# Overlapping the first expert slots with the slot-weight matmuls; re-placed scratch, split order, and rotating expert registers on the tensor engine

A Trainium2 kernel in raw Bass, reviewed for correctness before it was run.

## The reference

~~~python
import numpy as np
import jax
import jax.numpy as jnp
def _softmax(x, axis=-1):
    return jax.nn.softmax(x, axis=axis)
def _gelu(x):
    return jax.nn.gelu(x, approximate=True)
def _silu(x):
    return jax.nn.silu(x)
def _sigmoid(x):
    return jax.nn.sigmoid(x)
def _layernorm(x, axis=-1, eps=1e-05):
    m = jnp.mean(x, axis=axis, keepdims=True)
    v = jnp.var(x, axis=axis, keepdims=True)
    return (x - m) / jnp.sqrt(v + eps)
def _scatter_add(tgt, idx, src, axis=0):
    return tgt.at[idx].add(src)
def _segment_sum(src, seg, n):
    return jax.ops.segment_sum(src, seg, n)
kernel_name = 'mk_xattn_ffn_d1_seqx_r4_2a7713'
def setup_inputs(seed: int=0):
    np.random.seed(seed)
    _w = jnp.asarray
    def _rec_inputs():
        import jax
        import jax.numpy as jnp
        _rk = jax.random.key(seed)
        x = -0.000125 + 0.9999 * jax.random.normal(jax.random.fold_in(_rk, 1), (2, 1024, 256), jnp.float32)
        _lenS = 1024 - jax.random.randint(jax.random.fold_in(_rk, 7), (2,), 0, max(1, 1024 // 4) + 1, jnp.int32)
        _lenS2 = 64 - jax.random.randint(jax.random.fold_in(_rk, 8), (2,), 0, max(1, 64 // 4) + 1, jnp.int32)
        _ctx_1024P = jax.random.normal(jax.random.fold_in(_rk, 11), (2, 16, 256), jnp.float32)
        _ctx_1024c = jax.random.dirichlet(jax.random.fold_in(_rk, 511), 0.3 * jnp.ones((16,), jnp.float32), (2, 64))
        _ctx_1024t = jnp.einsum('bsk,bkd->bsd', _ctx_1024c, _ctx_1024P)
        _ctx_1024t = _ctx_1024t * jax.lax.rsqrt(jnp.mean(jnp.square(_ctx_1024t)) + 1e-12) * 0.953939
        ctx_1024 = -1.52775e-05 + 0.999936 * (_ctx_1024t + 0.3 * jax.random.normal(jax.random.fold_in(_rk, 611), (2, 64, 256), jnp.float32))
        return (x, ctx_1024)
    x, ctx_1024 = _rec_inputs()
    def _L0_xattn_setup():
        import jax, jax.numpy as jnp
        import numpy as np
        B, R, U, D = (16, 512, 512, 256)
        EPS_ATT = 1e-08
        EPS_LN = 1e-06
        key = jax.random.key(seed)
        ks = jax.random.split(key, 6)
        s = 1.0 / np.sqrt(D)
        return {'Q': jax.random.normal(ks[0], (B, R, D), dtype=jnp.float32), 'K': jax.random.normal(ks[1], (B, U, D), dtype=jnp.float32), 'V': jax.random.normal(ks[2], (B, U, D), dtype=jnp.float32), 'W1': jax.random.normal(ks[3], (D, D), dtype=jnp.float32) * s, 'b1': jnp.zeros((D,), dtype=jnp.float32), 'W2': jax.random.normal(ks[4], (D, D), dtype=jnp.float32) * s, 'b2': jnp.zeros((D,), dtype=jnp.float32), 'gamma': jnp.ones((D,), dtype=jnp.float32), 'beta': jnp.zeros((D,), dtype=jnp.float32)}
    _L0_xattn_all = _L0_xattn_setup()
    _L0_xattn_in = {k: v for k, v in _L0_xattn_all.items() if k in ('W1', 'b1', 'W2', 'b2', 'gamma', 'beta')}
    del _L0_xattn_all
    def _L0_ffn_setup():
        import jax, jax.numpy as jnp
        import numpy as np
        B, T, C = (4, 512, 256)
        E, F, K = (8, 512, 2)
        key = jax.random.key(seed)
        k0, k1, k2, k3 = jax.random.split(key, 4)
        s = lambda d: 1.0 / np.sqrt(d)
        x = jax.random.normal(k0, (B, T, C), dtype=jnp.float32)
        Wr = jax.random.normal(k1, (E, C), dtype=jnp.float32) * s(C)
        W1 = jax.random.normal(k2, (E, 2 * F, C), dtype=jnp.float32) * s(C)
        W2 = jax.random.normal(k3, (E, C, F), dtype=jnp.float32) * s(F)
        return {'x': x, 'Wr': Wr, 'W1': W1, 'W2': W2}
    _L0_ffn_all = _L0_ffn_setup()
    _L0_ffn_in = {k: v for k, v in _L0_ffn_all.items() if k in ('Wr', 'W1', 'W2')}
    del _L0_ffn_all
    return {'x': x, 'ctx_1024': ctx_1024, 'L0_xattn_W1': _L0_xattn_in['W1'], 'L0_xattn_b1': _L0_xattn_in['b1'], 'L0_xattn_W2': _L0_xattn_in['W2'], 'L0_xattn_b2': _L0_xattn_in['b2'], 'L0_xattn_gamma': _L0_xattn_in['gamma'], 'L0_xattn_beta': _L0_xattn_in['beta'], 'L0_ffn_Wr': _L0_ffn_in['Wr'], 'L0_ffn_W1': _L0_ffn_in['W1'], 'L0_ffn_W2': _L0_ffn_in['W2']}
def reference(x, ctx_1024, L0_xattn_W1, L0_xattn_b1, L0_xattn_W2, L0_xattn_b2, L0_xattn_gamma, L0_xattn_beta, L0_ffn_Wr, L0_ffn_W1, L0_ffn_W2):
    import jax
    import jax.numpy as jnp
    def _L0_xattn_ref(Q, K, V, W1, b1, W2, b2, gamma, beta):
        import jax, jax.numpy as jnp
        import numpy as np
        B, R, U, D = (16, 512, 512, 256)
        EPS_ATT = 1e-08
        EPS_LN = 1e-06
        d_model = Q.shape[-1]
        scale = jnp.sqrt(jnp.asarray(d_model, jnp.float32) + EPS_ATT)
        scores = jnp.einsum('brd,bud->bru', Q, K) / scale
        att = jax.nn.softmax(scores, axis=-1)
        V_att = jnp.einsum('bru,bud->brd', att, V)
        def layer_norm(x):
            mu = jnp.mean(x, axis=-1, keepdims=True)
            var = jnp.mean(jnp.square(x - mu), axis=-1, keepdims=True)
            return gamma * (x - mu) / jnp.sqrt(var + EPS_LN) + beta
        X = layer_norm(Q + V_att)
        ffn = jnp.maximum(X @ W1 + b1, 0.0) @ W2 + b2
        return layer_norm(ffn + X)
    def _L0_ffn_ref(x, Wr, W1, W2):
        import jax, jax.numpy as jnp
        import numpy as np
        B, T, C = (4, 512, 256)
        E, F, K = (8, 512, 2)
        Bb, Tt, Cc = x.shape
        flat = x.reshape(-1, Cc)
        N = flat.shape[0]
        logits = flat @ Wr.T
        weights, ids = jax.lax.top_k(logits, K)
        weights = jax.nn.softmax(weights, axis=-1)
        rows = jnp.arange(N)[:, None]
        router_weights = jnp.zeros((N, E), dtype=flat.dtype).at[rows, ids].add(weights)
        h = jnp.einsum('nc,efc->nef', flat, W1)
        val, gate = (h[..., :F], h[..., F:])
        act = val * jax.nn.silu(gate)
        expert_outputs = jnp.einsum('nef,ecf->nec', act, W2)
        out = jnp.einsum('nec,ne->nc', expert_outputs, router_weights)
        return out.reshape(Bb, Tt, Cc)
    x = x + _L0_xattn_ref(_layernorm(x, axis=-1), ctx_1024, ctx_1024, L0_xattn_W1, L0_xattn_b1, L0_xattn_W2, L0_xattn_b2, L0_xattn_gamma, L0_xattn_beta)
    x = x + _L0_ffn_ref(_layernorm(x, axis=-1), L0_ffn_Wr, L0_ffn_W1, L0_ffn_W2)
    return x
_drawn_inputs = setup_inputs
def setup_inputs(seed=0):
    import zlib
    import numpy as np
    out = dict(_drawn_inputs(seed))
    spreads = {'L0_xattn_b1': (0.0, 0.1),
     'L0_xattn_b2': (0.0, 0.1),
     'L0_xattn_gamma': (1.0, 0.2),
     'L0_xattn_beta': (0.0, 0.1)}
    factors = {}
    for name, (base, spread) in spreads.items():
        noise = np.random.default_rng([zlib.crc32(name.encode()), seed]).standard_normal(out[name].shape)
        drawn = base * np.exp(spread * noise) if base else spread * noise
        out[name] = jnp.asarray(drawn.astype(out[name].dtype))
    for name, factor in factors.items():
        out[name] = (out[name] * factor).astype(out[name].dtype)
    return out
~~~

## The kernel before

This version passed the check below.

Parts that the change does not touch are left out, as marked.

~~~python
import concourse.bass as bass
from concourse import mybir
from contextlib import ExitStack
def xattn_then_sparse_experts(nc, x, xT, ctx_kv, aW1, aW2, vec_cols, b2, gamma, beta, WrT, eW1, eW2, flat_dram, out):
    f32, f32r, bf16, i32 = mybir.dt.float32, mybir.dt.float32r, mybir.dt.bfloat16, mybir.dt.int32
    ACT = mybir.ActivationFunctionType
    ALU = mybir.AluOpType
    AX = mybir.AxisListType
    P = 128
    N, D = x.shape
    B, U, _ = ctx_kv.shape
    E, _, F2 = eW1.shape
    F = F2 // 2
    KD = D // P
    KF = F // P
    T = N // P
    G = 4
    NG = T // G
    TH = T // B
    TOPK = 2
    Q32 = TOPK * T
    NS = TOPK * T + E - 1
    SCALE = 1.0 / 16.0
    EPS_IN, EPS_LN = 1e-5, 1e-6
# ... lines 25 to 32 left out
    with ctx:
        def sb(name, shape, dt=f32):
            return ctx.enter_context(nc.sbuf_tensor(name, shape, dt))
        def sem(name):
            return ctx.enter_context(nc.semaphore(name))
# ... lines 38 to 97 left out
        pcol = sb("pcol", [P, 3])
        eid = sb("eid", [1, NS], i32)
        slotw = sb("slotw", [P, NS])
        gi = sb("gi", [P, NS], i32)
        si = sb("si", [P, NS], i32)
        both = sb("both", [P, T * E], bf16)
        NX = 4
        free = [0]
        zn_flat = zn[:, :, :].rearrange("p t c -> p (t c)")
        def scratch(*dims):
# ... lines 108 to 113 left out
            if len(dims) == 1:
                return ap
            return ap.rearrange(f"p ({' '.join(names)}) -> p {' '.join(names)}", **dict(zip(names, dims)))
        lg = sb("lg", [P, T, E])
        old_w1 = aw1[:, :, :].rearrange("p k n -> p (k n)")
# ... lines 119 to 125 left out
        dm, ex, den = scratch(T), scratch(T), scratch(T)
        free[0] = NX * D
        ntf, ends, starts = scratch(E), scratch(E), scratch(E)
        tp, nti = scratch(E).bitcast(i32), scratch(E).bitcast(i32)
        posi, hii, loi = (scratch(Q32).bitcast(i32) for _ in range(3))
        pos, lof = scratch(Q32), scratch(Q32)
        ROUND_DOWN = 2 ** 15 - P
        hib = scratch(Q32 // 2).bitcast(bf16)
        wrest = scratch(2, Q32)
        wpart = scratch(3, Q32 // 2).bitcast(bf16)
        old_prob = prob[:, :, :].rearrange("p t u -> p (t u)")
        sval, sk, stok, padg, pads, w01 = (old_prob[:, a * NS:(a + 1) * NS] for a in range(6))
        iota_sq = scratch(NS * Q32 // 2).bitcast(bf16).rearrange("p (s q) -> p s q", s=NS)
        ge = probT[0:1, 0:NS * E].rearrange("p (s e) -> p s e", e=E)
        eidf = probT[0:1, NS * E:NS * E + NS]
        assert free[0] <= 2 * G * D and NS * (E + 1) <= G * P
        ohlo = xt_area[:, :].bitcast(bf16).rearrange("p (q n) -> p q n", q=Q32)
        work_b = work[:, 0:6 * NS * Q32 // 2].bitcast(bf16).rearrange("p (a s q) -> p a s q", a=6, s=NS)
        ohs, whose, weight = work_b[:, 0], work_b[:, 1:3], work_b[:, 3:6]
        at = [0, 0]
        def area(i, n):
            at[i] += n
            return (work, xt_area)[i][:, at[i] - n:at[i]]
        X = zn_flat[:, 0:NX * D].rearrange("p (b c) -> p b c", b=NX)
        XTb = area(0, D).bitcast(bf16).rearrange("p (b k n) -> p b k n", b=2, k=KD)
        S = area(0, 2 * F).rearrange("p (b f) -> p b f", b=2)
        A = area(0, 2 * F).rearrange("p (b f) -> p b f", b=2)
        Y = area(1, 2 * D).rearrange("p (b c) -> p b c", b=2)
        ATb = area(1, F // 2).bitcast(bf16).rearrange("p (k n) -> p k n", k=KF)
        chunks, frees = [], []
        def w1_chunks(e, free_at):
            for k in range(KD):
                chunks.append((w1_v[:, e, k, :], W1h[:, e, k, :], W1l[:, e, k, :]))
                frees.append(free_at)
        def w2_chunk(e, free_at):
            chunks.append((w2_v[:, e, :, :], W2h[:, e, :, :].rearrange("p k c -> p (k c)"),
                           W2l[:, e, :, :].rearrange("p k c -> p (k c)")))
            frees.append(free_at)
        for e in range(E // 2):
            w1_chunks(e, None)
        for g in range(NG):
            w1_chunks(E // 2 + g, ("qu", g))
            if g > 0:
                w2_chunk(2 * g - 2, ("xs", g - 1))
                w2_chunk(2 * g - 1, ("xs", g - 1))
        w2_chunk(E - 2, ("xs", NG - 1))
        w2_chunk(E - 1, ("xs", NG - 1))
        NC = len(chunks)
        DVE_CHUNKS = (10, 12, 13, 14, 16)
        spare = xt_area[:, :].rearrange("p (b f) -> p b f", b=2)
        MORE = 7
        place = [c % 2 if c < MORE else (2, 3, 1, 0)[(c - MORE) % 4] for c in range(NC)]
        LOAD = (((2,), ()), ((3, 4), ()), ((5,), (6, 7, 8)), ((9,), (10,)), ((11, 12, 13, 14, 15), (16,)))
        ROUND = (((), ()), ((1, 2), (3,)), ((4,), (5,)), ((6,), (7,)), ((8, 9), (10, 11, 12, 13, 14, 15)), ((16, 17), ()))
        SPLIT = (((), (1, 2)), ((), (3,)), ((4,), (5,)), ((6,), (7, 8, 9)), ((11,), (15,)))
        def rest(table):
            return range(max(c for two in table for one in two for c in one) + 1, NC)
        def staged(c):
            return stage[:, place[c], :] if place[c] < 2 else spare[:, place[c] - 2, :]
        def uses(c):
            return place[:c + 1].count(place[c])
        def before(c):
            return max((d for d in range(c) if place[d] == place[c]), default=None)
        def split_count(c):
            return sum((d in DVE_CHUNKS) == (c in DVE_CHUNKS) for d in range(c + 1))
        with nc.sbuf_tensor("stage", [P, 2, F2], f32) as stage:
            pass
        XTh, XTl = (sb(name, [P, 2, KD, P], f32r) for name in ("XT_high", "XT_low"))
        ATh, ATl = (sb(name, [P, KF, P], f32r) for name in ("AT_high", "AT_low"))
        bank = [ctx.enter_context(nc.psum_tensor(f"bank{i}", [P, 512], f32)) for i in range(8)]
        psH = [bank[0], bank[1]]
        psS, psPT = bank[2], bank[3]
# ... lines 198 to 200 left out
        psX, psA = bank[6], bank[7]
        psC, psR, psW = bank[2], bank[3], bank[5]
        kv_in, aw_in, vec_in, wr_in = sem("kv_in"), sem("aw_in"), sem("vec_in"), sem("wr_in")
        x_in = [sem(f"x_in{g}") for g in range(NG)]
# ... lines 205 to 242 left out
        def wait_split(eng, c):
            eng.wait_ge(low_dve if c in DVE_CHUNKS else low_pool, split_count(c))
        def wait_place(eng, c):
            if frees[c] is not None:
# ... lines 247 to 258 left out
        def _(sp):
# ... lines 260 to 267 left out
            def load_chunk(c):
# ... lines 269 to 274 left out
                if len(src.shape) == 3:
                    dst = dst.rearrange("p (k c) -> p k c", k=KF)
                sp.dma_start(dst, src).then_inc(stage_in[place[c]], 16)
            def store_x1(g):
                ts = slice(G * g, G * g + G)
# ... lines 280 to 327 left out
        def _(pool):
# ... lines 329 to 341 left out
            def norm(n, g):
                ts = slice(G * g, G * g + G)
                pool.wait_ge(mv_ok[n], G * g + G)
                nc.gpsimd.tensor_tensor(ve[:, n, ts, :], mv[:, n, :, :], epsr[:, 1 if n in (1, 2) else 0, :, :],
                                        ALU.add).then_inc(ve_ok[n], 1)
                pool.wait_ge(ve_ok[n], g + 1)
                nc.gpsimd.tensor_tensor(rstd[:, n, ts], ve[:, n, ts, 1], mhalf[:], ALU.pow).then_inc(rstd_ok[n], 1)
# ... lines 349 to 361 left out
            def x_beta(g):
                pool.wait_ge(q_ok, G * g + G)
                for t in range(G * g, G * g + G):
                    nc.gpsimd.tensor_tensor(xs[:, t, :], xs[:, t, :], betaB[:], ALU.add).then_inc(xb_ok, 1)
            norm(0, 0)
            nc.gpsimd.memset(ones3[:], 1.0).then_inc(ones3_ok, 1)
# ... lines 368 to 418 left out
            for a in range(3):
                nc.gpsimd.tensor_tensor(wpart[:, a, :], w, zero[:, 0:Q32], ALU.add).then_inc(wpart_ok, 1)
                pool.wait_ge(wpart_ok, 2 * a + 1)
                if a < 2:
# ... lines 423 to 426 left out
            for a in range(2):
                nc.gpsimd.tensor_tensor(weight[:, a], ohs, bc(wpart[:, a, None, :], (P, NS, Q32)),
                                        ALU.mult).then_inc(weight_pool, 1)
            pool.wait_ge(gi_ok, 1)
            for g in range(NG):
# ... lines 432 to 434 left out
            def gather(s):
                if s >= NX:
                    pool.wait_ge(X_tr, s - NX + 1)
                nc.gpsimd.indirect_dma_start(X[:, s % NX, :], None, flat_dram[:, :],
                                             bass.IndirectOffsetOnAxis(gi[:, s:s + 1], 0)).then_inc(gathered[s % NX], 16)
            for s in range(NX - 1):
                gather(s)
            pool.wait_ge(route_ok, 1)
            for s in range(NS):
# ... lines 444 to 448 left out
                nc.gpsimd.indirect_dma_start(out[:, :], bass.IndirectOffsetOnAxis(si[:, s:s + 1], 0), Y[:, s % 2, :], None,
                                             compute_op=ALU.add).then_inc(scattered, 16)
            pool.wait_ge(scattered, 16 * NS)
        @block.scalar
        def _(act):
# ... lines 454 to 504 left out
            def take_f_t(g):
                act.wait_ge(fT_tr, g + 1)
                if g + 1 < NG:
                    act.wait_ge(h_mm, KD * (g + 2))
                else:
                    act.wait_ge(lg_mm, NG - 1)
                for k in range(KD):
                    nc.scalar.copy(nT[:, k, :], psT[k][:]).then_inc(fT_ok, 1)
            def split_high(c):
                act.wait_ge(stage_in[place[c]], 16 * uses(c))
                nc.scalar.copy(chunks[c][1], staged(c)).then_inc(high_ok, 1)
            act.wait_ge(kT_tr, 1)
# ... lines 517 to 520 left out
            for i in range(NG + 2):
# ... lines 522 to 527 left out
                if i <= NG:
                    for c in ROUND[i][0]:
                        split_high(c)
                if i + 1 < NG:
                    queries(i + 1)
                if i >= 2:
                    expert_rows(i - 2)
                    if i > NG:
                        for c in ROUND[i][0]:
                            split_high(c)
                    take_f_t(i - 2)
                if i < NG:
                    attention_rows(i)
                if i + 1 < NG:
                    exponentials(i + 1)
                for c in ROUND[i][1]:
                    split_high(c)
            for c in rest(ROUND):
                if c == NC - 4:
                    act.wait_ge(dm_ok, 1)
                    nc.scalar.activation(ex[:], dm[:], ACT.Exp).then_inc(ex_ok, 1)
                split_high(c)
            act.wait_ge(low_dve, len(DVE_CHUNKS))
            act.wait_ge(low_pool, NC - len(DVE_CHUNKS))
            def take_xt(s, b, early=False):
                act.wait_ge(X_tr, s + 1)
                if not early:
                    act.wait_ge(val_mm, s - 1)
                ps = psX[:, 0:D].rearrange("p (k n) -> p k n", k=KD)
                nc.scalar.copy(XTh[:, b, :, :], ps).then_inc(XTh_ok, 1)
                nc.scalar.copy(XTb[:, b, :, :], ps).then_inc(XTb_ok, 1)
            def silu(s, b, early=False):
                act.wait_ge(gate_mm, s + 1)
                if not early:
                    act.wait_ge(A_ok, s - 1)
                nc.scalar.activation(S[:, b, :], psG[b][:], ACT.Silu).then_inc(silu_ok, 1)
            def take_at(s, first=False):
                act.wait_ge(A_tr, s + 1)
                if not first:
                    act.wait_ge(y_mm, s)
                ps = psA[:].rearrange("p (k n) -> p k n", k=KF)
                nc.scalar.copy(ATh[:], ps).then_inc(ATh_ok, 1)
                nc.scalar.copy(ATb[:], ps).then_inc(ATb_ok, 1)
            def weigh(s, b, early=False):
                act.wait_ge(y_mm, s + 1)
                if not early:
                    act.wait_ge(scattered, 16 * (s - 1))
                nc.scalar.activation(Y[:, b, :], psY[b][:, 0:D], ACT.Copy, scale=slotw[:, bass.ds(s, 1)]).then_inc(Y_ok, 1)
            take_xt(0, 0, True)
            silu(0, 0, True)
# ... lines 578 to 580 left out
            take_xt(2, 0)
            act.wait_ge(slotw_ok, 1)
            weigh(0, 0, True)
            silu(2, 0)
# ... lines 585 to 604 left out
        def _(dve):
# ... lines 606 to 633 left out
            def attended(g):
# ... lines 635 to 641 left out
                for j in range(G):
# ... lines 643 to 645 left out
                    nc.vector.scalar_tensor_tensor(out=zn[:, r, :], in0=psO[j // 2][:, (j % 2) * D:(j % 2 + 1) * D],
                                                   scalar=rz[:, t:t + 1], in1=qu[:, t, :],
                                                   op0=ALU.mult, op1=ALU.add).then_inc(z_ok, 1)
                dve.wait_ge(z_ok, G * g + G)
                norm_stats(1, g, zn, G * (g % 2))
            def ffn_sum(g):
                for j in range(G):
# ... lines 653 to 656 left out
                    nc.vector.tensor_tensor(qu[:, t, :], psO[j // 2][:, (j % 2) * D:(j % 2 + 1) * D], zn[:, r, :],
                                            ALU.add).then_inc(u_ok, 1)
                dve.wait_ge(u_ok, G * g + G)
                norm_stats(2, g, qu, G * g)
            def after_attention(g):
# ... lines 662 to 667 left out
                for t in range(G * g, G * g + G):
                    nc.vector.scalar_tensor_tensor(out=xs[:, t, :], in0=qu[:, t, :], scalar=rstd[:, 2, t:t + 1],
                                                   in1=xs[:, t, :], op0=ALU.mult, op1=ALU.add).then_inc(x1_ok, 1)
                dve.wait_ge(x1_ok, G * g + G)
                norm_stats(3, g, xs, G * g)
# ... lines 673 to 680 left out
            dve.wait_ge(vec_in, 48)
            nc.vector.tensor_tensor(bb[:, 0, :], rows[0:1, 0, :], rows[0:1, 1, :], ALU.add).then_inc(bb_d, 1)
            for a in range(3):
                dve.wait_ge(bb_d, 2 * a + 1)
                nc.vector.tensor_copy(bbp[:, a, :], bb[:, a, :]).then_inc(bb_ok if a == 2 else bb_d, 1)
                if a < 2:
                    dve.wait_ge(bb_d, 2 * a + 2)
# ... lines 688 to 693 left out
            dve.wait_ge(b1_mm, 1)
            nc.vector.tensor_tensor(b1f[:], psH[0][:, 0:KD], cols[:, 2, :], ALU.add).then_inc(b1_ok, 1)
            for i in range(NG + 3):
                if i >= 3:
# ... lines 698 to 713 left out
            n = [0]
            def link(ins):
                n[0] += 1
                ins.then_inc(step, 1)
                dve.wait_ge(step, n[0])
            v = nc.vector
            TE = (P, T, E)
# ... lines 721 to 724 left out
            for c in range(TOPK):
                src = (lg, lg2)[c]
                link(v.reduce_max(m12[:, c, :], src[:], AX.X))
                link(v.tensor_tensor(pick[:], src[:], bc(m12[:, c, :, None], TE), ALU.is_ge))
                link(v.tensor_tensor(pick[:], pick[:], prioB, ALU.mult))
                link(v.reduce_max(pmax[:, c, :], pick[:], AX.X))
                link(v.tensor_tensor(oh[:, c, :, :], bc(pmax[:, c, :, None], TE), prioB, ALU.is_equal))
                if c == 0:
                    link(v.scalar_tensor_tensor(out=lg2[:], in0=oh[:, 0, :, :], scalar=-3e38, in1=lg[:],
                                                op0=ALU.mult, op1=ALU.add))
            v.tensor_tensor(dm[:], m12[:, 1, :], m12[:, 0, :], ALU.subtract).then_inc(dm_ok, 1)
            v.tensor_tensor(both[:].rearrange("p (t e) -> p t e", t=T), oh[:, 0, :, :], oh[:, 1, :, :], ALU.add).then_inc(both_ok, 1)
            dve.wait_ge(count_mm, 1)
            dve.wait_ge(ex_ok, 1)
            v.tensor_scalar(den[:], ex[:], 1.0, None, ALU.add).then_inc(step, 1)
            n[0] += 1
            link(v.tensor_copy(totE[:], psC[:, T * E:2 * T * E].rearrange("p (t e) -> p e t", t=T)))
            v.reciprocal(wts[:, 0, :], den[:]).then_inc(step, 1)
            n[0] += 1
            link(v.tensor_tensor_scan(incl[:].rearrange("p e t -> p (e t)"), first0[:].rearrange("p e t -> p (e t)"),
                                      totE[:].rearrange("p e t -> p (e t)"), 0.0, ALU.mult, ALU.add))
            v.tensor_tensor(wts[:, 1, :], ex[:], wts[:, 0, :], ALU.mult).then_inc(wts_ok, 1)
            v.tensor_scalar(tp[:], incl[:, :, T - 1], float(P - 1), None, ALU.add).then_inc(step, 1)
            n[0] += 1
            link(v.tensor_tensor(excl[:], incl[:], totE[:], ALU.subtract))
            link(v.tensor_scalar(nti[:], tp[:], ROUND_DOWN, None, ALU.bitwise_and))
            link(v.tensor_copy(ntf[:], nti[:]))
            link(v.tensor_tensor_scan(ends[:], ones8[:], ntf[:], 0.0, ALU.mult, ALU.add))
            link(v.tensor_tensor(starts[:], ends[:], ntf[:], ALU.subtract))
            link(v.tensor_tensor(base[:], bc(starts[:, None, :], TE), excl[:].rearrange("p e t -> p t e"), ALU.add))
            link(v.tensor_tensor(rank[:], psC[:, 0:T * E].rearrange("p (t e) -> p t e", t=T), base[:], ALU.add))
            link(v.tensor_tensor(rsel[:], oh[:], bc(rank[:, None, :, :], (P, TOPK, T, E)), ALU.mult))
            link(v.reduce_sum(pos[:].rearrange("p (c t) -> p c t", c=TOPK), rsel[:], AX.X))
            link(v.tensor_copy(posi[:], pos[:]))
            v.tensor_scalar(hii[:], posi[:], ROUND_DOWN, None, ALU.bitwise_and).then_inc(step, 1)
            n[0] += 1
            link(v.tensor_scalar(loi[:], posi[:], P - 1, None, ALU.bitwise_and))
            v.tensor_copy(hib[:], hii[:]).then_inc(step, 1)
            n[0] += 1
            link(v.tensor_copy(lof[:], loi[:]))
            dve.wait_ge(flat_out[NG - 2], 16)
            dve.wait_ge(flat_out[NG - 1], 16)
            dve.wait_ge(fT_tr, NG)
            dve.wait_ge(lg_mm, NG)
            dve.wait_ge(iota_sq_ok, 1)
            SQ = (P, NS, Q32)
            v.tensor_tensor(ohs, iota_sq, bc(hib[:, None, :], SQ), ALU.is_equal).then_inc(ohs_ok, 1)
            dve.wait_ge(ohs_ok, 1)
            v.tensor_tensor(whose[:, 0], ohs, bc(qp1[:, None, :], SQ), ALU.mult).then_inc(whose_ok, 1)
            v.tensor_scalar(whose[:, 1], ohs, pcol[:, 2:3], None, ALU.mult).then_inc(whose_ok, 1)
            for c in range(NC):
                if place[c] >= 2 and c not in DVE_CHUNKS:
                    wait_split(dve, c)
            for q in range(Q32):
                v.tensor_scalar(ohlo[:, q, :], iota_p[:], lof[:, q:q + 1], None, ALU.is_equal).then_inc(ohlo_ok, 1)
            dve.wait_ge(slot_mm, 1)
            which, row = psR[:, 0:NS], psR[:, NS:2 * NS]
            v.tensor_scalar(sk[:], which, T + 0.5, -float(N), ALU.is_gt, ALU.mult).then_inc(step, 1)
            v.tensor_scalar(padg[:], which, 0.5, pcol[:, 0:1], ALU.is_lt, ALU.mult).then_inc(step, 1)
            v.tensor_scalar(pads[:], which, 0.5, pcol[:, 1:2], ALU.is_lt, ALU.mult).then_inc(step, 1)
            n[0] += 3
            link(v.tensor_scalar(sval[:], which, float(P), None, ALU.mult))
            link(v.tensor_tensor(sk[:], sk[:], sval[:], ALU.add))
            link(v.tensor_tensor(stok[:], sk[:], row, ALU.add))
            v.scalar_tensor_tensor(out=gi[:], in0=padg[:], scalar=-float(P), in1=stok[:], op0=ALU.add, op1=ALU.add).then_inc(gi_ok, 1)
            v.scalar_tensor_tensor(out=si[:], in0=pads[:], scalar=-float(P), in1=stok[:], op0=ALU.add, op1=ALU.add).then_inc(route_ok, 1)
            link(v.tensor_tensor(ge[:], bc(iota_s[0:1, :, None], (1, NS, E)), bc(ends[0:1, None, :], (1, NS, E)), ALU.is_ge))
            link(v.reduce_sum(eidf[:], ge[:], AX.X))
            v.tensor_scalar(eid[:], eidf[:], float(E - 1), None, ALU.min).then_inc(eid_ok, 1)
            dve.wait_ge(wpart_ok, 5)
            v.tensor_tensor(weight[:, 2], ohs, bc(wpart[:, 2, None, :], SQ), ALU.mult).then_inc(weight_dve, 1)
            dve.wait_ge(weight_mm, 1)
            link(v.tensor_copy(w01[:], psW[:, 0:NS]))
            link(v.tensor_tensor(w01[:], w01[:], psW[:, NS:2 * NS], ALU.add))
            v.tensor_tensor(slotw[:], w01[:], psW[:, 2 * NS:3 * NS], ALU.add).then_inc(slotw_ok, 1)
            def product(s, b, early=False):
                dve.wait_ge(val_mm, s + 1)
                dve.wait_ge(silu_ok, s + 1)
                if not early:
                    dve.wait_ge(A_tr, s - 1)
                v.tensor_tensor(A[:, b, :], psV[b][:], S[:, b, :], ALU.mult).then_inc(A_ok, 1)
            def low_xt(s, b, early=False):
                dve.wait_ge(XTh_ok, s + 1)
                dve.wait_ge(XTb_ok, s + 1)
                if not early:
                    dve.wait_ge(val_mm, s - 1)
                v.tensor_tensor(XTl[:, b, :, :], psX[:, 0:D].rearrange("p (k n) -> p k n", k=KD),
                                XTh[:, b, :, :].bitcast(f32), ALU.subtract).then_inc(XTl_ok, 1)
            def low_at(s, first=False):
                dve.wait_ge(ATh_ok, s + 1)
                dve.wait_ge(ATb_ok, s + 1)
                if not first:
                    dve.wait_ge(y_mm, s)
                v.tensor_tensor(ATl[:], psA[:].rearrange("p (k n) -> p k n", k=KF), ATh[:].bitcast(f32),
                                ALU.subtract).then_inc(ATl_ok, 1)
            low_xt(0, 0, True)
            low_xt(1, 1, True)
            product(0, 0, True)
            low_at(0, True)
            low_xt(2, 0)
            product(1, 1, True)
            low_at(1)
            low_xt(3, 1)
            product(2, 0)
            with dve.Fori(0, (NS - 5) // 2) as i:
                for b in (1, 0):
                    s = 2 * i + 4 - b
                    low_at(s - 1)
                    low_xt(s + 1, 1 - b)
                    product(s, b)
            low_at(NS - 3)
            low_xt(NS - 1, 0)
            product(NS - 2, 1)
            low_at(NS - 2)
            product(NS - 1, 0)
            low_at(NS - 1)
        @block.tensor
        def _(pe):
            pe.wait_ge(ident_ok, 1)
            pe.wait_ge(k_cent, B)
            for k in range(KD):
                for b in range(B):
                    c = (k * B + b) * U
                    last = nc.tensor.transpose(psT[0][:, c:c + U], kc[:, b, k * P:(k + 1) * P], ident[0:U, 0:U])
            last.then_inc(kT_tr, 1)
            def scores(g):
                pe.wait_ge(xT_in[g], 16)
                if g == 0:
                    pe.wait_ge(kT_ok, 1)
                else:
                    pe.wait_ge(exp_ok, G * g)
                for j in range(G):
                    for k in range(KD):
                        last = nc.tensor.matmul(psS[:, j * B * U:(j + 1) * B * U], xTs[:, g % 2, k, j * P:(j + 1) * P], kT[:, k, :],
                                                start=(k == 0), stop=(k == KD - 1))
                last.then_inc(score_mm, 1)
            def prob_t(g):
# ... lines 862 to 864 left out
                for j in range(G):
                    last = nc.tensor.transpose(psPT[0:U, j * P:(j + 1) * P], prob[:, j, :], ident[:])
                last.then_inc(pT_tr, 1)
            def pv(g):
# ... lines 869 to 924 left out
            def expert_t(g):
                pe.wait_ge(flat_ok, G * g + G)
                if g + 1 < NG:
                    pe.wait_ge(nT_ok, KD * (g + 2))
                else:
                    pe.wait_ge(fT_ok, KD * (NG - 1))
                rows_t(g, fT_tr)
            def logits(g):
# ... lines 933 to 935 left out
                if g + 1 < NG:
                    pe.wait_ge(h_ok, KD * (g + 2))
                else:
                    pe.wait_ge(lg_ok, NG - 1)
                for j in range(G):
                    for k in range(KD):
                        last = nc.tensor.matmul(psH[1][:, j * P:(j + 1) * P], nT[:, k, j * P:(j + 1) * P], wr[:, k, :],
                                                start=(k == 0), stop=(k == KD - 1))
                last.then_inc(lg_mm, 1)
# ... lines 945 to 947 left out
            for m in range(KD):
                for k in range(KD):
                    last = nc.tensor.matmul(psH[0][:, m:m + 1], aw1[:, k, m * P:(m + 1) * P], cols[:, 1, k:k + 1],
                                            start=(k == 0), stop=(k == KD - 1))
            last.then_inc(b1_mm, 1)
# ... lines 953 to 955 left out
                if i < NG:
                    prob_t(i)
                if 1 <= i <= NG:
                    ffn_up(i - 1)
                if i < NG:
                    pv(i)
                if 1 <= i <= NG:
                    ffn_down(i - 1)
                if i >= 2:
                    expert_t(i - 2)
                if i + 1 < NG:
                    scores(i + 1)
                if i >= 2:
                    logits(i - 2)
            pe.wait_ge(both_ok, 1)
            nc.tensor.matmul(psC[:, 0:T * E], tri[:], both[:], start=True, stop=True)
            nc.tensor.matmul(psC[:, T * E:2 * T * E], onesb[:], both[:], start=True, stop=True).then_inc(count_mm, 1)
            pe.wait_ge(whose_ok, 2)
            for q in range(Q32):
                pe.wait_ge(ohlo_ok, q + 1)
                last = nc.tensor.matmul(psR[:, 0:2 * NS], ohlo[:, q, :], whose[:, :, :, q].rearrange("p a s -> p (a s)"),
                                        start=(q == 0), stop=(q == Q32 - 1))
            last.then_inc(slot_mm, 1)
            pe.wait_ge(weight_pool, 2)
            pe.wait_ge(weight_dve, 1)
            for q in range(Q32):
                last = nc.tensor.matmul(psW[:, 0:3 * NS], ohlo[:, q, :], weight[:, :, :, q].rearrange("p a s -> p (a s)"),
                                        start=(q == 0), stop=(q == Q32 - 1))
            last.then_inc(weight_mm, 1)
            pe.wait_ge(eid_ok, 1)
            pe.wait_ge(high_ok, NC)
            pe.wait_ge(low_dve, len(DVE_CHUNKS))
            pe.wait_ge(low_pool, NC - len(DVE_CHUNKS))
            def expert(s):
                return pe.value_load(eid[0:1, bass.ds(s, 1)], min_val=0, max_val=E - 1)
            def w1_at(w, e, k, h):
                return w[:, bass.ds(e, 1), k, h * F:(h + 1) * F].rearrange("p a f -> p (a f)")
            def w2_at(w, e, k):
                return w[:, bass.ds(e, 1), k, :].rearrange("p a c -> p (a c)")
            def rows_in(s, x, n, first=False):
                pe.wait_ge(gathered[x], 16 * n)
                if not first:
                    pe.wait_ge(XTl_ok, s)
                for k in range(KD):
                    last = nc.tensor.transpose(psX[:, k * P:(k + 1) * P], X[:, x, k * P:(k + 1) * P], ident[:])
                last.then_inc(X_tr, 1)
            def gate(s, b, e, early=False):
                pe.wait_ge(XTh_ok, s + 1)
                if not early:
                    pe.wait_ge(silu_ok, s - 1)
                for k in range(KD):
                    nc.tensor.matmul(psG[b][:], XTh[:, b, k, :], w1_at(W1h, e, k, 1), start=(k == 0), stop=False)
                pe.wait_ge(XTb_ok, s + 1)
                for k in range(KD):
                    nc.tensor.matmul(psG[b][:], XTb[:, b, k, :], w1_at(W1l, e, k, 1), start=False, stop=False)
                pe.wait_ge(XTl_ok, s + 1)
                for k in range(KD):
                    last = nc.tensor.matmul(psG[b][:], XTl[:, b, k, :], w1_at(W1h, e, k, 1), start=False, stop=(k == KD - 1))
                last.then_inc(gate_mm, 1)
            def val(s, b, e, early=False):
                if not early:
                    pe.wait_ge(A_ok, s - 1)
                parts = ((XTh, W1h), (XTb, W1l), (XTl, W1h))
                for i, (xp, wp) in enumerate(parts):
                    for k in range(KD):
                        last = nc.tensor.matmul(psV[b][:], xp[:, b, k, :], w1_at(wp, e, k, 0),
                                                start=(i == 0 and k == 0), stop=(i == 2 and k == KD - 1))
                last.then_inc(val_mm, 1)
            def act_t(s, b, first=False):
                pe.wait_ge(A_ok, s + 1)
                if not first:
                    pe.wait_ge(ATl_ok, s)
                for k in range(KF):
                    last = nc.tensor.transpose(psA[:, k * P:(k + 1) * P], A[:, b, k * P:(k + 1) * P], ident[:])
                last.then_inc(A_tr, 1)
            def down(s, b, e, early=False):
                pe.wait_ge(ATh_ok, s + 1)
                if not early:
                    pe.wait_ge(Y_ok, s - 1)
                for k in range(KF):
                    nc.tensor.matmul(psY[b][:, 0:D], ATh[:, k, :], w2_at(W2h, e, k), start=(k == 0), stop=False)
                pe.wait_ge(ATb_ok, s + 1)
                for k in range(KF):
                    nc.tensor.matmul(psY[b][:, 0:D], ATb[:, k, :], w2_at(W2l, e, k), start=False, stop=False)
                pe.wait_ge(ATl_ok, s + 1)
                for k in range(KF):
                    last = nc.tensor.matmul(psY[b][:, 0:D], ATl[:, k, :], w2_at(W2h, e, k), start=False, stop=(k == KF - 1))
                last.then_inc(y_mm, 1)
            def steady(s, b, x, n, e_down, e):
                down(s - 2, b, e_down)
                gate(s, b, e)
                act_t(s - 1, 1 - b)
                val(s, b, e)
                if n is not None:
                    rows_in(s + 1, x, n)
            rows_in(0, 0, 1, True)
            e0, e1, e2 = expert(0), expert(1), expert(2)
            gate(0, 0, e0, True)
            val(0, 0, e0, True)
            rows_in(1, 1, 1)
            gate(1, 1, e1, True)
            act_t(0, 0, True)
            val(1, 1, e1, True)
            rows_in(2, 2, 1)
            down(0, 0, e0, True)
            gate(2, 0, e2)
            act_t(1, 1)
            val(2, 0, e2)
            rows_in(3, 3, 1)
            pe.wait_ge(slotw_ok, 1)
            def four(i, end=False):
                es = [expert(NX * i + 1), expert(NX * i + 2), expert(NX * i + 3)]
                for j in range(NX):
                    s = NX * i + 3 + j
                    if j > 0:
                        es.append(expert(s))
                    steady(s, (3 + j) % 2, j, None if end and j == NX - 1 else i + 2, es[j], es[j + 2])
            rounds = (NS - 3) // NX
            with pe.Fori(0, rounds - 1) as i:
                four(i)
            four(rounds - 1, True)
            e = expert(NS - 2)
            e_last = expert(NS - 1)
            down(NS - 2, 1, e)
            act_t(NS - 1, 0)
            down(NS - 1, 0, e_last)
def kernel(x, ctx_1024, L0_xattn_W1, L0_xattn_b1, L0_xattn_W2, L0_xattn_b2, L0_xattn_gamma, L0_xattn_beta,
           L0_ffn_Wr, L0_ffn_W1, L0_ffn_W2):
    import numpy as np
    import concourse.bacc as bacc
    from concourse import mybir
    from concourse.bass_utils import run_bass_kernel_spmd
    x = np.asarray(x)
    Bb, R, D = x.shape
    N = Bb * R
    flat = np.ascontiguousarray(x.reshape(N, D))
    ins = {
        "x": flat,
        "xT": np.ascontiguousarray(flat.T),
        "ctx_kv": np.ascontiguousarray(ctx_1024),
        "aW1": np.ascontiguousarray(L0_xattn_W1),
        "aW2": np.ascontiguousarray(L0_xattn_W2),
        "vec_cols": np.ascontiguousarray(np.stack([L0_xattn_gamma, L0_xattn_beta, L0_xattn_b1])
                                         .reshape(3, D // 128, 128).transpose(2, 0, 1)),
# ... lines 1100 to 1105 left out
    }
    nc = bacc.Bacc("TRN2", target_bir_lowering=False, num_devices=1)
    aps = [nc.dram_tensor(f"in_{k}", v.shape, mybir.dt.from_np(v.dtype), kind="ExternalInput").ap() for k, v in ins.items()]
    flat_dram = nc.dram_tensor("flat_rows", (N, D), mybir.dt.float32, kind="Internal").ap()
    out = nc.dram_tensor("out_rows", (N + 128, D), mybir.dt.float32, kind="ExternalOutput").ap()
    xattn_then_sparse_experts(nc, *aps, flat_dram, out)
    r = run_bass_kernel_spmd(nc, [{f"in_{k}": v for k, v in ins.items()}], core_ids=[0])
    return r.results[0]["out_rows"][:N].reshape(Bb, R, D)
~~~

## The change

The change shortens the stretch between routing and the expert loop. The slot-weight matmuls and `slotw` move behind the first slot's gate and value matmuls, and `S`, `A` and `XTb` are re-placed so that work can start while `ohs`, `weight` and `ohlo` are still in use. `ohlo` is built in two halves, so the first half waits only for the staging place it overwrites, and three ScalarE splits and the router's `Exp` move later. Expert ids are kept in four rotating registers, each loaded one slot ahead, in place of repeated value loads.

~~~diff
--- before.py
+++ after.py
@@ -141,16 +141,16 @@
         assert free[0] <= 2 * G * D and NS * (E + 1) <= G * P
         ohlo = xt_area[:, :].bitcast(bf16).rearrange("p (q n) -> p q n", q=Q32)
         work_b = work[:, 0:6 * NS * Q32 // 2].bitcast(bf16).rearrange("p (a s q) -> p a s q", a=6, s=NS)
         ohs, whose, weight = work_b[:, 0], work_b[:, 1:3], work_b[:, 3:6]
-        at = [0, 0]
+        at = [NS * Q32 // 2, 0]
         def area(i, n):
             at[i] += n
             return (work, xt_area)[i][:, at[i] - n:at[i]]
         X = zn_flat[:, 0:NX * D].rearrange("p (b c) -> p b c", b=NX)
-        XTb = area(0, D).bitcast(bf16).rearrange("p (b k n) -> p b k n", b=2, k=KD)
         S = area(0, 2 * F).rearrange("p (b f) -> p b f", b=2)
         A = area(0, 2 * F).rearrange("p (b f) -> p b f", b=2)
+        XTb = work[:, 3 * NS * Q32:3 * NS * Q32 + D].bitcast(bf16).rearrange("p (b k n) -> p b k n", b=2, k=KD)
         Y = area(1, 2 * D).rearrange("p (b c) -> p b c", b=2)
         ATb = area(1, F // 2).bitcast(bf16).rearrange("p (k n) -> p k n", k=KF)
         chunks, frees = [], []
         def w1_chunks(e, free_at):
@@ -175,9 +175,9 @@
         spare = xt_area[:, :].rearrange("p (b f) -> p b f", b=2)
         MORE = 7
         place = [c % 2 if c < MORE else (2, 3, 1, 0)[(c - MORE) % 4] for c in range(NC)]
         LOAD = (((2,), ()), ((3, 4), ()), ((5,), (6, 7, 8)), ((9,), (10,)), ((11, 12, 13, 14, 15), (16,)))
-        ROUND = (((), ()), ((1, 2), (3,)), ((4,), (5,)), ((6,), (7,)), ((8, 9), (10, 11, 12, 13, 14, 15)), ((16, 17), ()))
+        ROUND = (((), ()), ((1, 2), (3,)), ((4,), (5,)), ((6,), (7,)), ((8, 9), (10, 11, 12, 13, 14)), ((15,), ()))
         SPLIT = (((), (1, 2)), ((), (3,)), ((4,), (5,)), ((6,), (7, 8, 9)), ((11,), (15,)))
         def rest(table):
             return range(max(c for two in table for one in two for c in one) + 1, NC)
         def staged(c):
@@ -542,9 +542,9 @@
                     exponentials(i + 1)
                 for c in ROUND[i][1]:
                     split_high(c)
             for c in rest(ROUND):
-                if c == NC - 4:
+                if c == NC - 2:
                     act.wait_ge(dm_ok, 1)
                     nc.scalar.activation(ex[:], dm[:], ACT.Exp).then_inc(ex_ok, 1)
                 split_high(c)
             act.wait_ge(low_dve, len(DVE_CHUNKS))
@@ -771,13 +771,14 @@
             v.tensor_tensor(ohs, iota_sq, bc(hib[:, None, :], SQ), ALU.is_equal).then_inc(ohs_ok, 1)
             dve.wait_ge(ohs_ok, 1)
             v.tensor_tensor(whose[:, 0], ohs, bc(qp1[:, None, :], SQ), ALU.mult).then_inc(whose_ok, 1)
             v.tensor_scalar(whose[:, 1], ohs, pcol[:, 2:3], None, ALU.mult).then_inc(whose_ok, 1)
-            for c in range(NC):
-                if place[c] >= 2 and c not in DVE_CHUNKS:
-                    wait_split(dve, c)
-            for q in range(Q32):
-                v.tensor_scalar(ohlo[:, q, :], iota_p[:], lof[:, q:q + 1], None, ALU.is_equal).then_inc(ohlo_ok, 1)
+            for half in (1, 0):
+                for c in range(NC):
+                    if place[c] == 2 + half and c not in DVE_CHUNKS:
+                        wait_split(dve, c)
+                for q in range(half * Q32 // 2, (half + 1) * Q32 // 2):
+                    v.tensor_scalar(ohlo[:, q, :], iota_p[:], lof[:, q:q + 1], None, ALU.is_equal).then_inc(ohlo_ok, 1)
             dve.wait_ge(slot_mm, 1)
             which, row = psR[:, 0:NS], psR[:, NS:2 * NS]
             v.tensor_scalar(sk[:], which, T + 0.5, -float(N), ALU.is_gt, ALU.mult).then_inc(step, 1)
             v.tensor_scalar(padg[:], which, 0.5, pcol[:, 0:1], ALU.is_lt, ALU.mult).then_inc(step, 1)
@@ -792,12 +793,8 @@
             link(v.reduce_sum(eidf[:], ge[:], AX.X))
             v.tensor_scalar(eid[:], eidf[:], float(E - 1), None, ALU.min).then_inc(eid_ok, 1)
             dve.wait_ge(wpart_ok, 5)
             v.tensor_tensor(weight[:, 2], ohs, bc(wpart[:, 2, None, :], SQ), ALU.mult).then_inc(weight_dve, 1)
-            dve.wait_ge(weight_mm, 1)
-            link(v.tensor_copy(w01[:], psW[:, 0:NS]))
-            link(v.tensor_tensor(w01[:], w01[:], psW[:, NS:2 * NS], ALU.add))
-            v.tensor_tensor(slotw[:], w01[:], psW[:, 2 * NS:3 * NS], ALU.add).then_inc(slotw_ok, 1)
             def product(s, b, early=False):
                 dve.wait_ge(val_mm, s + 1)
                 dve.wait_ge(silu_ok, s + 1)
                 if not early:
@@ -818,8 +815,12 @@
                 v.tensor_tensor(ATl[:], psA[:].rearrange("p (k n) -> p k n", k=KF), ATh[:].bitcast(f32),
                                 ALU.subtract).then_inc(ATl_ok, 1)
             low_xt(0, 0, True)
             low_xt(1, 1, True)
+            dve.wait_ge(weight_mm, 1)
+            link(v.tensor_copy(w01[:], psW[:, 0:NS]))
+            link(v.tensor_tensor(w01[:], w01[:], psW[:, NS:2 * NS], ALU.add))
+            v.tensor_tensor(slotw[:], w01[:], psW[:, 2 * NS:3 * NS], ALU.add).then_inc(slotw_ok, 1)
             product(0, 0, True)
             low_at(0, True)
             low_xt(2, 0)
             product(1, 1, True)
@@ -970,25 +971,23 @@
             pe.wait_ge(both_ok, 1)
             nc.tensor.matmul(psC[:, 0:T * E], tri[:], both[:], start=True, stop=True)
             nc.tensor.matmul(psC[:, T * E:2 * T * E], onesb[:], both[:], start=True, stop=True).then_inc(count_mm, 1)
             pe.wait_ge(whose_ok, 2)
-            for q in range(Q32):
-                pe.wait_ge(ohlo_ok, q + 1)
+            for i in range(Q32):
+                q = (i + Q32 // 2) % Q32
+                pe.wait_ge(ohlo_ok, i + 1)
                 last = nc.tensor.matmul(psR[:, 0:2 * NS], ohlo[:, q, :], whose[:, :, :, q].rearrange("p a s -> p (a s)"),
-                                        start=(q == 0), stop=(q == Q32 - 1))
+                                        start=(i == 0), stop=(i == Q32 - 1))
             last.then_inc(slot_mm, 1)
-            pe.wait_ge(weight_pool, 2)
-            pe.wait_ge(weight_dve, 1)
-            for q in range(Q32):
-                last = nc.tensor.matmul(psW[:, 0:3 * NS], ohlo[:, q, :], weight[:, :, :, q].rearrange("p a s -> p (a s)"),
-                                        start=(q == 0), stop=(q == Q32 - 1))
-            last.then_inc(weight_mm, 1)
             pe.wait_ge(eid_ok, 1)
             pe.wait_ge(high_ok, NC)
             pe.wait_ge(low_dve, len(DVE_CHUNKS))
             pe.wait_ge(low_pool, NC - len(DVE_CHUNKS))
-            def expert(s):
-                return pe.value_load(eid[0:1, bass.ds(s, 1)], min_val=0, max_val=E - 1)
+            expert_regs = [pe.alloc_register(f"expert{j}") for j in range(NX)]
+            def load_expert(s, j):
+                pe.reg_load(expert_regs[j % NX], eid[0:1, bass.ds(s, 1)])
+            def expert(j):
+                return pe.snap(expert_regs[j % NX], min_val=0, max_val=E - 1)
             def w1_at(w, e, k, h):
                 return w[:, bass.ds(e, 1), k, h * F:(h + 1) * F].rearrange("p a f -> p (a f)")
             def w2_at(w, e, k):
                 return w[:, bass.ds(e, 1), k, :].rearrange("p a c -> p (a c)")
@@ -1040,46 +1039,50 @@
                 pe.wait_ge(ATl_ok, s + 1)
                 for k in range(KF):
                     last = nc.tensor.matmul(psY[b][:, 0:D], ATl[:, k, :], w2_at(W2h, e, k), start=False, stop=(k == KF - 1))
                 last.then_inc(y_mm, 1)
-            def steady(s, b, x, n, e_down, e):
-                down(s - 2, b, e_down)
+            def steady(s, j, n, last=False):
+                b, e = j % 2, expert(j)
+                if not last:
+                    load_expert(s + 1, j + 1)
+                down(s - 2, b, expert(j - 2))
                 gate(s, b, e)
                 act_t(s - 1, 1 - b)
                 val(s, b, e)
-                if n is not None:
-                    rows_in(s + 1, x, n)
+                if not last:
+                    rows_in(s + 1, (j + 1) % NX, n)
+            for s in range(3):
+                load_expert(s, s)
             rows_in(0, 0, 1, True)
-            e0, e1, e2 = expert(0), expert(1), expert(2)
-            gate(0, 0, e0, True)
-            val(0, 0, e0, True)
+            gate(0, 0, expert(0), True)
+            val(0, 0, expert(0), True)
             rows_in(1, 1, 1)
-            gate(1, 1, e1, True)
+            pe.wait_ge(weight_pool, 2)
+            pe.wait_ge(weight_dve, 1)
+            for q in range(Q32):
+                last = nc.tensor.matmul(psW[:, 0:3 * NS], ohlo[:, q, :], weight[:, :, :, q].rearrange("p a s -> p (a s)"),
+                                        start=(q == 0), stop=(q == Q32 - 1))
+            last.then_inc(weight_mm, 1)
+            gate(1, 1, expert(1), True)
             act_t(0, 0, True)
-            val(1, 1, e1, True)
+            val(1, 1, expert(1), True)
             rows_in(2, 2, 1)
-            down(0, 0, e0, True)
-            gate(2, 0, e2)
+            load_expert(3, 3)
+            down(0, 0, expert(0), True)
+            gate(2, 0, expert(2))
             act_t(1, 1)
-            val(2, 0, e2)
+            val(2, 0, expert(2))
             rows_in(3, 3, 1)
             pe.wait_ge(slotw_ok, 1)
-            def four(i, end=False):
-                es = [expert(NX * i + 1), expert(NX * i + 2), expert(NX * i + 3)]
-                for j in range(NX):
-                    s = NX * i + 3 + j
-                    if j > 0:
-                        es.append(expert(s))
-                    steady(s, (3 + j) % 2, j, None if end and j == NX - 1 else i + 2, es[j], es[j + 2])
             rounds = (NS - 3) // NX
             with pe.Fori(0, rounds - 1) as i:
-                four(i)
-            four(rounds - 1, True)
-            e = expert(NS - 2)
-            e_last = expert(NS - 1)
-            down(NS - 2, 1, e)
+                for j in range(NX):
+                    steady(NX * i + 3 + j, 3 + j, i + 2)
+            for j in range(NX):
+                steady(NX * (rounds - 1) + 3 + j, 3 + j, rounds + 1, j == NX - 1)
+            down(NS - 2, 1, expert(NS - 2))
             act_t(NS - 1, 0)
-            down(NS - 1, 0, e_last)
+            down(NS - 1, 0, expert(NS - 1))
 def kernel(x, ctx_1024, L0_xattn_W1, L0_xattn_b1, L0_xattn_W2, L0_xattn_b2, L0_xattn_gamma, L0_xattn_beta,
            L0_ffn_Wr, L0_ffn_W1, L0_ffn_W2):
     import numpy as np
     import concourse.bacc as bacc
~~~

## The check

The check is the build for the chip, then a run in the instruction-level simulator with its race detector on. The run must end, and the outputs must be finite and agree with the reference within bounds. The ways it can end:

A. it passes
B. a data race: two accesses to the same memory (SBUF, PSUM or DRAM) that nothing orders, a PSUM bank conflict among them
C. a semaphore race: a wait that different increments can meet, or an increment or clear that is not ordered with a wait and can change what the wait sees
D. deadlock or hang: instructions wait on each other for ever, whether the build finds the cycle, the simulator stops, or the run times out
E. NaN or inf turns up in an output or on the way
F. wrong values: finite, but they differ from the reference by more than the check allows
G. a read of memory that was never written or still holds another tile's data, or an access out of bounds
H. the build refuses the kernel: no space, an operand or instruction that the hardware rules do not allow, or a check of the builder such as low-precision accumulation
I. the chip stops the program with an error

## The review, before the run

Sizes: `Q32 = 32`, `NS = 39`, `NC = 24`, `rounds = 9`.

**Scratch in `work`.** `ohs` is 0:624, `whose` 624:1872, `weight` 1872:3744. The new places are `S` 624:1648, `A` 1648:2672, `XTb` 3744:4000.
- `S[:, 0]` covers only `whose`. `silu(0)` waits `gate_mm`, which PE raises after the slot matmuls have read `whose`. Safe.
- `A[:, 0]` covers the end of `whose` and the start of `weight`. `product(0)` follows `dve.wait_ge(weight_mm, 1)`. Safe.
- `XTb` lies past `weight`, and `ohs` is no longer overwritten, so DVE's late `weight[:, 2]` is safe. `work` must have 4000 columns. Its declaration is hidden, but the waits on `flat_out`, `fT_tr` and `lg_mm` suggest 4096. Older users of those columns are ordered through DVE, then PE, then `X_tr`.

**Scratch in `xt_area`.** `ohlo` is now live longer.
- `ATb` waits `A_tr` 1, which PE raises after the weight matmuls.
- `Y` waits `slotw_ok`. Both are safe.

**Halves of `ohlo`.** `q` 16..31 covers f32 columns 1024:2048, which is place 3 (chunks 8, 12, 16, 20). Pool is awaited for 8 and 20; DVE split 12 and 16 itself earlier. `q` 0..15 is place 2 (7, 11, 15, 19, 23), all Pool's. PE uses `q = (i + 16) % 32` with `ohlo_ok >= i + 1`, matching the write order, and start/stop follow `i`.

**PSUM.** `psW` is bank 5. The retained `slotw_ok` wait, before the first `down(1)`, implies that this bank is `psY[1]`. `psC` and `psR` are fully read before `eid_ok`, which PE awaits before any gate or value matmul.

**Start-up cycle.** PE runs `rows_in(0)`, `gate(0)`, `val(0)`, `rows_in(1)`, the weight matmuls, then `gate(1)`. DVE runs `low_xt(0)`, `low_xt(1)`, the `weight_mm` wait, `slotw`, then `product(0)`. `low_xt(1)` needs only `rows_in(1)` and `take_xt(1)`. `act_t(0)` needs `A_ok`, which follows work PE has already issued. `weight_pool` rises before the gathers. No cycle. `step` counting stays consistent after the move.

**Registers.** Slot `s` uses register `s % 4`. Before `down(s-2)`, `load_expert(s + 1, j + 1)` overwrites the register of `s - 3`, last used one slot earlier. In the loop `s = 4i + 3 + j`, `x = j`, `n = i + 2`, as before. The last trip reaches `s = 38` and skips the load. `expert(37)` and `expert(38)` read registers 1 and 2, still valid. Each use goes through `snap`, so a rewritten register does not leave a stale value. The API form and liveness over the back edge are small risks.

**Split order, the least trusted place.** `rest(ROUND)` is now 16..23, so `c == NC - 2` (22) is reached.
- `Exp` now follows `split_high(20)` and `split_high(21)`. Their loads need the low split of 16 (DVE) and of 17 (Pool). No DVE split appears between `dm` and the `ex_ok` wait, so 16 comes earlier. Pool's 17 belongs to `rest(SPLIT)`, expected before the `wpart` work.
- Chunk 16 now follows `take_f_t(3)`, which needs `fT_tr` 4 and `lg_mm` 3. Neither needs DVE past chunk 16: that split already had to follow `after_attention(3)`, because the old ScalarE order put it after `expert_rows(3)`.
- Chunk 15 moves from the end of ScalarE round 4 to after `expert_rows(3)`. Pool still splits it in `SPLIT[4][1]`. If Pool ran `norm(3, 3)` after that split, ScalarE and Pool would wait on each other for ever. That Pool loop is not shown. `SPLIT` has five entries where `ROUND` is padded to its six rounds, so a five-round Pool loop is likely, with the second slot at the round's end after all norms. That order is safe.

**Numerics.** The slot sums are small integers in a new order, and the weight sums are unchanged.

Chances: A 74, B 4, C 1, D 11, E 1, F 3, G 1, H 5, I 0.

Forecast: A

## The result

The version passed the check.

## An earlier try

An earlier version of this change failed with a data race:

~~~text
RaceCondition: Single-core race (core 0)
WRITE(work) without proper synchronization with prior op READ(work) which is Pool instruction #146, but this WRITE is only synchronized with Pool instructions through #144.
Prior Instruction I-423 :  PL TensorTensor out=[dt.bfloat16@work_set+4992:[[8192, 128], [1, 1248]]] in=[dt.bfloat16@work_set:[[8192, 128], [1, 1248]], dt.bfloat16@zn_set+2640:[[4096, 128], [0, 39], [1, 32]]] op=AluOpType.mult  update:S[weight_pool]++1
Current Instruction I-1004 : ACT TensorCopy out=[dt.bfloat16@work_set:[[8192, 128], [1, 256]]] in=[dt.float32@bank6_set:[[512, 128], [1, 256]]]  update:S[XTb_ok]++1
~~~

From that version to this one:

~~~diff
--- before.py
+++ after.py
@@ -136,26 +136,26 @@
         old_prob = prob[:, :, :].rearrange("p t u -> p (t u)")
         sval, sk, stok, padg, pads, w01 = (old_prob[:, a * NS:(a + 1) * NS] for a in range(6))
         iota_sq = scratch(NS * Q32 // 2).bitcast(bf16).rearrange("p (s q) -> p s q", s=NS)
         ge = probT[0:1, 0:NS * E].rearrange("p (s e) -> p s e", e=E)
         eidf = probT[0:1, NS * E:NS * E + NS]
         assert free[0] <= 2 * G * D and NS * (E + 1) <= G * P
         ohlo = xt_area[:, :].bitcast(bf16).rearrange("p (q n) -> p q n", q=Q32)
         work_b = work[:, 0:6 * NS * Q32 // 2].bitcast(bf16).rearrange("p (a s q) -> p a s q", a=6, s=NS)
         ohs, whose, weight = work_b[:, 0], work_b[:, 1:3], work_b[:, 3:6]
-        at = [0, 0]
+        at = [NS * Q32 // 2, 0]
         def area(i, n):
             at[i] += n
             return (work, xt_area)[i][:, at[i] - n:at[i]]
         X = zn_flat[:, 0:NX * D].rearrange("p (b c) -> p b c", b=NX)
-        XTb = area(0, D).bitcast(bf16).rearrange("p (b k n) -> p b k n", b=2, k=KD)
         S = area(0, 2 * F).rearrange("p (b f) -> p b f", b=2)
         A = area(0, 2 * F).rearrange("p (b f) -> p b f", b=2)
+        XTb = work[:, 3 * NS * Q32:3 * NS * Q32 + D].bitcast(bf16).rearrange("p (b k n) -> p b k n", b=2, k=KD)
         Y = area(1, 2 * D).rearrange("p (b c) -> p b c", b=2)
         ATb = area(1, F // 2).bitcast(bf16).rearrange("p (k n) -> p k n", k=KF)
         chunks, frees = [], []
         def w1_chunks(e, free_at):
             for k in range(KD):
                 chunks.append((w1_v[:, e, k, :], W1h[:, e, k, :], W1l[:, e, k, :]))
                 frees.append(free_at)
         def w2_chunk(e, free_at):
             chunks.append((w2_v[:, e, :, :], W2h[:, e, :, :].rearrange("p k c -> p (k c)"),
@@ -788,22 +788,18 @@
             link(v.tensor_tensor(sk[:], sk[:], sval[:], ALU.add))
             link(v.tensor_tensor(stok[:], sk[:], row, ALU.add))
             v.scalar_tensor_tensor(out=gi[:], in0=padg[:], scalar=-float(P), in1=stok[:], op0=ALU.add, op1=ALU.add).then_inc(gi_ok, 1)
             v.scalar_tensor_tensor(out=si[:], in0=pads[:], scalar=-float(P), in1=stok[:], op0=ALU.add, op1=ALU.add).then_inc(route_ok, 1)
             link(v.tensor_tensor(ge[:], bc(iota_s[0:1, :, None], (1, NS, E)), bc(ends[0:1, None, :], (1, NS, E)), ALU.is_ge))
             link(v.reduce_sum(eidf[:], ge[:], AX.X))
             v.tensor_scalar(eid[:], eidf[:], float(E - 1), None, ALU.min).then_inc(eid_ok, 1)
             dve.wait_ge(wpart_ok, 5)
             v.tensor_tensor(weight[:, 2], ohs, bc(wpart[:, 2, None, :], SQ), ALU.mult).then_inc(weight_dve, 1)
-            dve.wait_ge(weight_mm, 1)
-            link(v.tensor_copy(w01[:], psW[:, 0:NS]))
-            link(v.tensor_tensor(w01[:], w01[:], psW[:, NS:2 * NS], ALU.add))
-            v.tensor_tensor(slotw[:], w01[:], psW[:, 2 * NS:3 * NS], ALU.add).then_inc(slotw_ok, 1)
             def product(s, b, early=False):
                 dve.wait_ge(val_mm, s + 1)
                 dve.wait_ge(silu_ok, s + 1)
                 if not early:
                     dve.wait_ge(A_tr, s - 1)
                 v.tensor_tensor(A[:, b, :], psV[b][:], S[:, b, :], ALU.mult).then_inc(A_ok, 1)
             def low_xt(s, b, early=False):
                 dve.wait_ge(XTh_ok, s + 1)
                 dve.wait_ge(XTb_ok, s + 1)
@@ -814,18 +810,22 @@
             def low_at(s, first=False):
                 dve.wait_ge(ATh_ok, s + 1)
                 dve.wait_ge(ATb_ok, s + 1)
                 if not first:
                     dve.wait_ge(y_mm, s)
                 v.tensor_tensor(ATl[:], psA[:].rearrange("p (k n) -> p k n", k=KF), ATh[:].bitcast(f32),
                                 ALU.subtract).then_inc(ATl_ok, 1)
             low_xt(0, 0, True)
             low_xt(1, 1, True)
+            dve.wait_ge(weight_mm, 1)
+            link(v.tensor_copy(w01[:], psW[:, 0:NS]))
+            link(v.tensor_tensor(w01[:], w01[:], psW[:, NS:2 * NS], ALU.add))
+            v.tensor_tensor(slotw[:], w01[:], psW[:, 2 * NS:3 * NS], ALU.add).then_inc(slotw_ok, 1)
             product(0, 0, True)
             low_at(0, True)
             low_xt(2, 0)
             product(1, 1, True)
             low_at(1)
             low_xt(3, 1)
             product(2, 0)
             with dve.Fori(0, (NS - 5) // 2) as i:
                 for b in (1, 0):
~~~

## Which parts matter

Each of these was run through the same check:

- the change without its part at lines 546 to 779 (from `if c == NC - 4:`) of the kernel before: produced NaN or inf ("NonfiniteError: xt_area has 37 nan elements, 0.225830078125%")
- the change without its part at lines 1044 to 1081 (from `def steady(s, b, x, n, e_down, e):`) of the kernel before: was refused by the build ("ValueError: register read before any write: each register below is read on some control-flow path from the start of the program before any instruction writes it. Branch conditions are not evaluated, so a read that a runtime guard keeps from executing until after the first write counts too. For a register the compiler allocates, such a read returns whatever an earlier program left in the physical register it is assigned. /   engine PE: /     PE_expert0: first read by instruction I-2140 (RegisterMove) in block block_49_PE_1748, emitted at kernel.py:989 in ")

## Why

With `T = 16`, `E = 8`, `NS = 39` and `Q32 = 32`, the `work` scratch holds `ohs` at f32 columns 0:624, `whose` at 624:1872 and `weight` at 1872:3744.

**Place of `XTb`.** The earlier try had `XTb` at columns 0:256, on top of `ohs`. The report names a Pool multiply that reads 1248 bf16 elements from offset 0, which is `ohs`. It writes at 4992, which is `weight[:, 1]`. Against it stands the ScalarE copy of 256 elements into `XTb`.

In the kernel before, the weight matmuls preceded `rows_in(0)` on PE, so `X_tr` implied `pe.wait_ge(weight_pool, 2)`. Moving the matmuls later removed that order. Issuing the gathers after the multiplies on Pool did not replace it: the tool found the write ordered only through instruction #144.

This version does not restore the order. It separates the memory: `XTb = work[:, 3 * NS * Q32:3 * NS * Q32 + D]` is 3744:4000, behind `weight`. The report's row step of 8192 bf16 elements gives 4096 f32 columns, so it fits.

**`S` and `A`.** `at = [NS * Q32 // 2, 0]` starts `S` at 624, clear of `ohs`. `S[:, 0]` (624:1136) lies inside `whose`, which PE has read before `gate_mm`. `A` (1648:2672) covers the end of `whose` and part of `weight`. Its first write, `product(0, 0, True)`, follows `dve.wait_ge(weight_mm, 1)`. Had `at` stayed `[0, 0]` with `XTb` moved out, `S` would have started at 0 and `silu(0)` would have written over `ohs` with no order against Pool's two `weight` multiplies (by reading; not run).

**Place of `slotw`.** PE code order is `rows_in(0)`, `gate(0)` with its wait on `XTl_ok`, `val(0)`, `rows_in(1)`, weight matmuls. DVE now runs `low_xt(0)` and `low_xt(1)` before it waits for `weight_mm`.

In the earlier try the wait on `weight_mm` stood before `low_xt(0)` on DVE, and `gate(0)` stood before the weight matmuls on PE. DVE would have waited for PE while PE waited for `XTl_ok`. That cycle follows from reading; the race ended the run first.

**Halves of `ohlo`.** One `q` is 64 f32 columns, so `q` 16..31 lies on place 3 (chunks 8, 12, 16, 20) and `q` 0..15 on place 2, whose last chunk is 23. Writer and reader must use the same order, because `pe.wait_ge(ohlo_ok, i + 1)` only counts.

With the part at lines 546 to 779 left out, DVE writes from `q = 0` while PE reads from `q = 16`, and the run produced NaN. 37 NaN at 0.2258% means 16384 elements, exactly one `ohlo[:, q, :]`. So few NaN fits leftover fp32 chunk bytes read as bf16, which is an inference.

`start=(i == 0)` had to move too. With `q == 0`, the mid-sequence matmul would have cleared the written bits and dropped the first sixteen terms. This follows from the Trainium skill's "PSUM — Partial Sum Buffer" page; not run.

**Registers.** `load_expert(s + 1, j + 1)` overwrites the register of slot `s - 3`, last used by `down(s - 3)` in the previous step. At the end slots 37 and 38 sit in registers 1 and 2, still intact. With the part that holds the loads left out, the build refused: "register read before any write".

**Not settled.** The new `ROUND` and the place of `Exp` were not tested alone. They depend on left-out lines, as does the bank of `psG`, `psV` and `psY` against `psW`. The pass shows only that the whole holds.

## On a chip

No chip run is shown, so neither the gain in time nor the effect of real timing is known. `weigh` counts successive accumulating scatters on the one semaphore `scattered`. The Trainium skill's "DMA: Bandwidth & Descriptors" page says that two DMAs in flight on one semaphore can satisfy a count early and that overlapping accumulates into the same bytes can lose writes; whether lines 444 to 448 keep them apart is not shown.

## The review in hindsight

The forecast was right. The deciding step was the column map of `work`: `XTb` past `weight`, `S` only on `whose`, and `A` behind `weight_mm`. The earlier try failed at exactly this place.

The start-up walk of PE against DVE was the second step that mattered, since it covers the cycle that the earlier order contained.

Two weak points remain. The review found that `ohs` is no longer overwritten, which holds for every reader, but it named only "DVE's late `weight[:, 2]`"; the reader in the reported race was Pool's multiply. The same separation covers both, but the two Pool reads stand in the visible `for a in range(2)` loop and deserved a line.

It also put the least trust in the split order, while the runs shown point at the scratch placement, the `ohlo` order and the register loads. Much of the split order was left out, so the caution there was fair. "the waits on `flat_out`, `fT_tr` and `lg_mm` suggest 4096" was a guess at the width of `work`; the tool message confirms it.

## What to carry to other kernels

When a block of matmuls is moved later, list every buffer whose reuse was ordered only through its old position, and give each a new wait or separate memory; issuing a DMA after a compute instruction on the same engine did not count as that instruction's completion. When a producer's order is rotated, rotate the consumer's index with it, because a counting semaphore does not say which element is ready. When values move into hand-kept registers, check that every use has a load before it on every path, and that the register being overwritten has had its last use.
